# A change to a kernel

A Trainium2 kernel in raw Bass. Each change is traced through the code before it is run; then its result is given, and at the end why.

## The inputs

From the reference program:

~~~python
kernel_name = 'mk_decoder_postln_d1_seqx_r8_e1b203'
~~~

The reference program's inputs, by name, type and shape:

~~~text
x: float32 [1, 1024, 128]
ctx_1024: float32 [1, 6404, 128]
mask_SxS2_ik0: int32 [1024, 6404]
L0_attn_Wq: float32 [128, 128]
L0_attn_bq: float32 [128]
L0_attn_Wk: float32 [128, 8]
L0_attn_bk: float32 [8]
L0_attn_Wv: float32 [128, 8]
L0_attn_bv: float32 [8]
L0_attn_Wo: float32 [128, 128]
L0_attn_bo: float32 [128]
L0_xattn_Wq: float32 [128, 128]
L0_xattn_bq: float32 [128]
L0_xattn_Wk: float32 [128, 128]
L0_xattn_bk: float32 [128]
L0_xattn_Wv: float32 [128, 128]
L0_xattn_bv: float32 [128]
L0_xattn_Wo: float32 [128, 128]
L0_xattn_bo: float32 [128]
L0_ffn_router_w: float32 [8, 128]
L0_ffn_router_b: float32 [8]
L0_ffn_expert_w: float32 [8, 128, 128]
L0_ffn_expert_b: float32 [8, 128]
~~~

## The kernel

This version passes the check below. Parts that the changes do not touch are left out, as marked.

~~~python
from contextlib import ExitStack
from functools import partial
import concourse.bass as bass
from concourse import mybir
F32 = mybir.dt.float32
BF16 = mybir.dt.bfloat16
I32 = mybir.dt.int32
U8 = mybir.dt.uint8
ALU = mybir.AluOpType
ACT = mybir.ActivationFunctionType
AX = mybir.AxisListType
ds = bass.ds
P = 128
D = 128
Q = 1024
QT = Q // P
HEADS = 16
DH = D // HEADS
GH = 2
NG = HEADS // GH
KEYS = 6404
PAIR = 256
NP = -(-KEYS // PAIR)
KPAD = NP * PAIR
FRONT = KPAD - KEYS
NB = KPAD // P
SELF_PAIRS = Q // PAIR
MIN_PAIRS = 3
SPLIT = 3
SROWS = SPLIT * SPLIT * DH
PEN = SROWS
MAXROW = SROWS + 1
KR = MAXROW + SPLIT
CH = GH * PAIR // P
NBANK = GH * QT * PAIR // 512
E = 8
EPS = 1e-5
SCALE = float(DH) ** -0.5
PENALTY = -(2.0 ** 100)
VW = DH + 1
def decoder_layer(nc, t, out):
    ctx = ExitStack()
    with ctx:
        def sb(name, shape, dt=F32):
            return ctx.enter_context(nc.sbuf_tensor(name, shape, dt))
        def ps(name, shape):
            return ctx.enter_context(nc.psum_tensor(name, shape, F32))
        def sem(name):
            return ctx.enter_context(nc.semaphore(name))
        def dram(name, shape, dt):
            return nc.dram_tensor(name, shape, dt, kind="Internal").ap()
# ... lines 52 to 67 left out
        Kx = sb("Kx", [P, 3, GH, KPAD], BF16)
        prob = sb("prob", [P, CH, Q])
        Vs = sb("Vs", [P, Q // P, VW])
        Vx = sb("Vx", [P, NB, HEADS, VW])
        vst = sb("vst", [P, 2, GH, VW])
        real = sb("real", [P, NB])
        ctxs = sb("ctxs", [P, PAIR])
# ... lines 75 to 85 left out
        mxp = sb("mxp", [GH * QT, SPLIT, P], BF16)
        osb = sb("osb", [P, 512])
        rden = sb("rden", [P, 4, 2 * GH])
        attn = sb("attn", [P, QT, D])
# ... lines 90 to 105 left out
        coefT = sb("coefT", [E, P])
        qf, qr = prob[:, 0, :], prob[:, 1, :]
        qp = prob[:, 2:4, :].bitcast(BF16)[:, :, :].rearrange("p a q -> p (a q)")[:, 0:SPLIT * Q] \
            .rearrange("p (a q) -> p a q", a=SPLIT)
        aT = prob[:, 0, :]
        kp8 = [m_[0:DH, h * 4:h * 4 + 4, :].rearrange("p a b -> p (a b)") for m_, h in ((grow, 0), (grow, 1), (gcol, 0))]
        kf8 = gint[0:DH, 0:4, :].rearrange("p a b -> p (a b)").bitcast(F32)
# ... lines 113 to 123 left out
        ST = [ps(f"ST{n}", [P, Q]) for n in range(2)]
        SR = [ps(f"SR{n}", [P, 512]) for n in range(2)]
        O = ps("O", [P, 512])
        M = ps("M", [P, 512])
# ... lines 128 to 139 left out
        def S(name):
            return sems[name]
        block = ctx.enter_context(nc.Block())
        def kstack(a, g, rows, hh, start, size):
            if a == "s":
                return Kself[0:rows, ds(start, size)]
            return Kx[0:rows, g % 3, hh, ds(start, size)]
        def loop(eng, start, end):
            if isinstance(end, int):
                yield from range(start, end)
            else:
                with eng.Fori(start, end) as i:
                    yield i
        def at(eng, value):
            return value if isinstance(value, int) else eng.snap(value)
        def wait_count(eng, semaphore, value):
            eng.wait_ge(semaphore, value)
            eng.sem_inc(S("passed"), 1)
        def pe_attention(pe, a, n, n1, general):
            rows_r = SROWS if a == "s" else SROWS + 1
            def row_bank(g, U, i, j):
                pe.wait_ge(S(a + "_row_free"), U * NBANK + (j + 1))
                hh = j // (NBANK // GH)
                for r in range(2):
                    qt = 2 * (j % (NBANK // GH)) + r
                    o = SR[j % 2][:, r * PAIR:(r + 1) * PAIR]
                    mm = nc.tensor.matmul(o, Qs[0:rows_r, GH * g + hh, qt * P:(qt + 1) * P],
                                          kstack(a, g, rows_r, hh, i * PAIR, PAIR),
                                          start=True, stop=not general, skip_group_check=True)
                    if general:
                        mm = nc.tensor.matmul(o, penI[:, :], grow[:, qt, :], start=False, stop=True,
                                              skip_group_check=True)
                mm.then_inc(S(a + "_row_ready"), 1)
            def row_begin(U):
                if general:
                    pe.wait_ge(S("grow_ready"), U + 1)
            def row_end():
                if general:
                    pe.drain().then_inc(S("grow_free"), 1)
            def column(g, T, i, c):
                b, hh = c // GH, c % GH
                pe.wait_ge(S(a + "_exp"), T * CH + (c + 1))
                if general and c == 0:
                    pe.wait_ge(S("gcol_ready"), T + 1)
                for half in range(2):
                    mm = nc.tensor.matmul(ST[c % 2][:, half * 512:(half + 1) * 512],
                                          kstack(a, g, KR, hh, i * PAIR + b * P, P),
                                          Qs[0:KR, GH * g + hh, half * 512:(half + 1) * 512],
                                          start=True, stop=not general, skip_group_check=True)
                    if general:
                        for qt in range(4 * half, 4 * half + 4):
                            mm = nc.tensor.matmul(ST[c % 2][:, qt * P:(qt + 1) * P],
                                                  gcol[:, qt, b * P:(b + 1) * P], penI[:, :],
                                                  start=False, stop=(qt % 4 == 3),
                                                  skip_group_check=True)
                mm.then_inc(S(a + "_col_ready"), 1)
                if general and c == CH - 1:
                    pe.drain().then_inc(S("gcol_free"), 1)
            def values(T, i, b, back=0):
                pe.wait_ge(S(a + "_exp"), T * CH + (GH * b + GH + 2 - CH * back))
                if a == "x":
                    pe.wait_ge(S("v_staged"), T * 2 + (b + 1 - 2 * back))
                for hh in range(GH):
                    for half in range(2):
                        r = 32 * (2 * hh + half)
                        v = Vs[:, 2 * i + b, :] if a == "s" else vst[:, b, hh, :]
                        mm = nc.tensor.matmul(O[r:r + VW, :], v,
                                              prob[:, GH * b + hh, half * 512:(half + 1) * 512],
                                              start=False, stop=False, skip_group_check=True)
                mm.then_inc(S(a + "_pv"), 1)
            def clear_o(g):
                if g:
                    pe.wait_ge(S(a + "_o_copied"), g)
                nc.tensor.matmul(O[:, :], zrow[:, 0:P], zrow[:, :], start=True, stop=False,
                                 skip_group_check=True)
            def max_turn(g):
                pe.wait_ge(S(a + "_mx"), n1 * (g + 1))
                if g >= 2:
                    pe.wait_ge(S(a + "_normed"), g - 1)
                nc.tensor.transpose(M[0:GH * QT, 0:P], mx[:, g % 2, :], ident[:, :]) \
                    .then_inc(S(a + "_mx_turned"), 1)
            def o_turn(g):
                pe.wait_ge(S(a + "_o_copied"), g + 1)
                pe.wait_ge(S(a + "_mx_copied"), min(g + 2, NG))
                for t_ in range(4):
                    mm = nc.tensor.transpose(M[:, t_ * P:(t_ + 1) * P], osb[:, t_ * P:(t_ + 1) * P],
                                             ident[:, :])
                mm.then_inc(S(a + "_o_turned"), 1)
            def loaded(g):
                if a == "x":
                    pe.wait_ge(S(f"kx_in{g % 3}"), n * (4 * 16 * (g // 3 + 1)))
            loaded(0)
            row_begin(0)
            for j in range(NBANK):
                row_bank(0, 0, 0, j)
            row_end()
            for i in loop(pe, 1, n):
                row_begin(i)
                for j in range(NBANK):
                    row_bank(0, i, i, j)
                row_end()
            loaded(1)
            row_begin(n)
            for j in range(NBANK):
                row_bank(1, n, 0, j)
                if j == 1:
                    max_turn(0)
            row_end()
            for g in range(NG):
                rows = g + 1 < NG
                T0 = at(pe, n * g)
                pe.wait_ge(S(f"{a}_max_in{g % 2}"), 16 * SPLIT * (g // 2 + 1))
                U0 = at(pe, T0 + n + 1)
                if rows:
                    row_begin(U0)
                column(g, T0, 0, 0)
                if rows:
                    row_bank(g + 1, U0, 1, 0), row_bank(g + 1, U0, 1, 1)
                column(g, T0, 0, 1)
                if rows:
                    row_bank(g + 1, U0, 1, 2), row_bank(g + 1, U0, 1, 3)
                column(g, T0, 0, 2)
                clear_o(g)
                if rows:
                    row_bank(g + 1, U0, 1, 4), row_bank(g + 1, U0, 1, 5)
                if g:
                    o_turn(g - 1)
                column(g, T0, 0, 3)
                if rows:
                    row_bank(g + 1, U0, 1, 6), row_bank(g + 1, U0, 1, 7)
                    row_end()
                values(T0, 0, 0)
                for i in loop(pe, 1, n1):
                    T = at(pe, T0 + i)
                    U = at(pe, T + n + 1)
                    if rows:
                        row_begin(U)
                    column(g, T, i, 0)
                    if rows:
                        row_bank(g + 1, U, i + 1, 0), row_bank(g + 1, U, i + 1, 1)
                    column(g, T, i, 1)
                    if rows:
                        row_bank(g + 1, U, i + 1, 2), row_bank(g + 1, U, i + 1, 3)
                    values(T, i - 1 if a == "s" else None, 1, back=1)
                    column(g, T, i, 2)
                    if rows:
                        row_bank(g + 1, U, i + 1, 4), row_bank(g + 1, U, i + 1, 5)
                    column(g, T, i, 3)
                    if rows:
                        row_bank(g + 1, U, i + 1, 6), row_bank(g + 1, U, i + 1, 7)
                        row_end()
                    values(T, i, 0)
                more = g + 2 < NG
                T = at(pe, T0 + n1)
                U = at(pe, T + n + 1)
                if more:
                    loaded(g + 2)
                    row_begin(U)
                column(g, T, n1, 0)
                if more:
                    row_bank(g + 2, U, 0, 0), row_bank(g + 2, U, 0, 1)
                column(g, T, n1, 1)
                if rows:
                    max_turn(g + 1)
                values(T, n1 - 1 if a == "s" else None, 1, back=1)
                column(g, T, n1, 2)
                if more:
                    row_bank(g + 2, U, 0, 2), row_bank(g + 2, U, 0, 3)
                column(g, T, n1, 3)
                if more:
                    row_bank(g + 2, U, 0, 4), row_bank(g + 2, U, 0, 5)
                values(T, n1, 0)
                if more:
                    row_bank(g + 2, U, 0, 6), row_bank(g + 2, U, 0, 7)
                    row_end()
                values(T, n1, 1)
            o_turn(NG - 1)
        def act_attention(act, a, n):
            with act.Fori(0, n * NG) as T:
                for c in range(CH):
                    act.wait_ge(S(a + "_col_ready"), T * CH + (c + 1))
                    if c % GH == 0:
                        act.wait_ge(S(a + "_pv"), T * 2 + (c // GH + 1))
                    nc.scalar.activation(prob[:, c, :], ST[c % 2][:, :], ACT.Exp).then_inc(S(a + "_exp"), 1)
        def dve_attention(dve, a, n, n1):
            parts = [0]
            def row_max(g, U, j, first):
                dve.wait_ge(S(a + "_row_ready"), U * NBANK + (j + 1))
                o = mx[:, g % 2, 2 * j:2 * j + 2] if first else mxt[:, 2 * j:2 * j + 2]
                nc.vector.tensor_reduce(o, SR[j % 2][:, :].rearrange("p (r k) -> p r k", r=2), AX.X,
                                        ALU.max).then_inc(S(a + "_row_free"), 1)
            def row_later(g, U, updates):
                for j in range(NBANK):
                    row_max(g, U, j, False)
                dve.wait_ge(S(a + "_row_free"), U * NBANK + (NBANK + 2))
                nc.vector.tensor_tensor(mx[:, g % 2, :], mx[:, g % 2, :], mxt[:, :], ALU.max) \
                    .then_inc(S(a + "_mx"), 1)
                (dve.wait_ge if a == "s" else partial(wait_count, dve))(S(a + "_mx"), updates)
            def split_max(g):
                def chain(ins):
                    parts[0] += 1
                    ins.then_inc(S(a + "_mx_chain"), 1)
                    dve.wait_ge(S(a + "_mx_chain"), parts[0])
                dve.wait_ge(S(a + "_mx_turned"), g + 1)
                if g:
                    dve.wait_ge(S(f"{a}_max_in{(g - 1) % 2}"), 16 * SPLIT * ((g - 1) // 2 + 1))
                nc.vector.tensor_scalar(negm[:, :], M[0:GH * QT, 0:P], -1.0, None, ALU.mult) \
                    .then_inc(S(a + "_mx_copied"), 1)
                dve.wait_ge(S(a + "_mx_copied"), g + 1)
                chain(nc.vector.tensor_copy(mxp[:, 0, :], negm[:, :]))
                chain(nc.vector.tensor_tensor(negr[:, :], negm[:, :], mxp[:, 0, :], ALU.subtract))
                chain(nc.vector.tensor_copy(mxp[:, 1, :], negr[:, :]))
                chain(nc.vector.tensor_tensor(negm[:, :], negr[:, :], mxp[:, 1, :], ALU.subtract))
                nc.vector.tensor_copy(mxp[:, 2, :], negm[:, :]).then_inc(S(a + "_mx_parts"), 1)
                dve.wait_ge(S(a + "_mx_parts"), g + 1)
            def copy_o(g):
                dve.wait_ge(S(a + "_pv"), n * (2 * (g + 1)) + 2)
                nc.vector.tensor_copy(osb[:, :], O[:, :]).then_inc(S(a + "_o_copied"), 1)
            def normalise(g):
                dve.wait_ge(S(a + "_o_turned"), g + 1)
                o = M[:, :].rearrange("p (t h f r) -> p t h f r", t=4, h=GH, f=2)
                nc.vector.reciprocal(rden[:, :, :], M[:, :].rearrange("p (t s r) -> p t s r", t=4, s=4)
                                     [:, :, :, DH]).then_inc(S(a + "_rden"), 1)
                dve.wait_ge(S(a + "_rden"), g + 1)
                rd = rden[:, :, :].rearrange("p t (h f) -> p t h f", h=GH)
                for hh in range(GH):
                    for half in range(2):
                        h0 = (GH * g + hh) * DH
                        ins = nc.vector.tensor_tensor(
                            attn[:, 4 * half:4 * half + 4, h0:h0 + DH], o[:, :, hh, half, 0:DH],
                            rd[:, :, hh, half].unsqueeze(2).to_broadcast([P, 4, DH]), ALU.mult)
                ins.then_inc(S(a + "_normed"), 1)
            dve.sem_inc(S(a + "_row_free"), 2)
            for j in range(NBANK):
                row_max(0, 0, j, True)
            for i in loop(dve, 1, n):
                row_later(0, i, i)
            for j in range(NBANK):
                row_max(1, n, j, True)
                if j == 1:
                    split_max(0)
            for g in range(NG):
                T0 = at(dve, n * g)
                done = at(dve, n1 * (g + 1))
                if g:
                    copy_o(g - 1)
                if g + 1 < NG:
                    row_later(g + 1, at(dve, T0 + n + 1), done + 1)
                if g:
                    normalise(g - 1)
                if g + 1 < NG:
                    for i in loop(dve, 1, n1):
                        row_later(g + 1, at(dve, T0 + n + 1 + i), done + 1 + i)
                    U = at(dve, T0 + n + n)
                    for j in range(NBANK):
                        if g + 2 < NG:
                            row_max(g + 2, U, j, True)
                        if j == 1:
                            split_max(g + 1)
            copy_o(NG - 1)
            normalise(NG - 1)
        def sp_max_rows(sp, a, g):
            sp.wait_ge(S(a + "_mx_parts"), g + 1)
            for k in range(SPLIT):
                sp.dma_start(Qs[MAXROW + k:MAXROW + k + 1, GH * g:GH * (g + 1), :]
                             .rearrange("o h (t f) -> o (h t) f", f=P),
                             mxp[:, k, :]).then_inc(S(f"{a}_max_in{g % 2}"), 16)
        def split3(e, src, rest, parts, chain):
            chain(e.tensor_copy(parts[0], src))
            chain(e.tensor_tensor(rest, src, parts[0], ALU.subtract))
            chain(e.tensor_copy(parts[1], rest))
            chain(e.tensor_tensor(src, rest, parts[1], ALU.subtract))
            chain(e.tensor_copy(parts[2], src))
        def chainer(eng, name):
            n_ = [0]
            def chain(ins):
                n_[0] += 1
                ins.then_inc(S(name), 1)
                eng.wait_ge(S(name), n_[0])
            return chain
        @block.sync
        def _(sp):
            def load(dst, src, name):
                sp.dma_start(dst, src).then_inc(S(name), 16)
# ... lines 424 to 447 left out
            def stack_q(a):
                base = {"s": 0, "x": 1}[a]
                for k in range(SPLIT):
                    sp.wait_ge(S(a + "_q_parts"), 2 * k + 1)
                    load(qd[k], qp[:, k, :], "q_out")
                sp.wait_ge(S("q_out"), 48 * (base + 1))
                for k in range(SPLIT):
                    for b in range(SPLIT):
                        r = (k * SPLIT + b) * DH
                        load(Qs[r:r + DH, :, :], qd[k].rearrange("(h d) q -> d h q", d=DH), a + "_q_in")
# ... lines 458 to 462 left out
            for k in range(SPLIT):
                load(Kself[k * SPLIT * DH:(k + 1) * SPLIT * DH, :], ksd[:, :], "k_in")
            for g in range(NG):
                sp_max_rows(sp, "s", g)
            sp.wait_ge(S("steered"), 1)
# ... lines 468 to 470 left out
            load(tail[0, :].rearrange("(a b) -> a b", a=NB), penr[:, :], "krow")
            with sp.Fori(0, n) as i:
                p = sp.snap(nc.s_assert_within(p0 + i, 0, NP - 1))
                wait_count(sp, S("x_v_ready"), i)
# ... lines 475 to 482 left out
            def load_k(g):
                if g >= 3:
                    wait_count(sp, S("x_pv"), n * (2 * (g - 2)) + 2)
                with sp.Fori(0, n) as i:
                    p = sp.snap(nc.s_assert_within(p0 + i, 0, NP - 1))
                    for k in range(SPLIT):
# ... lines 489 to 496 left out
            for g in range(3):
                load_k(g)
            for g in range(NG):
                sp_max_rows(sp, "x", g)
                if g >= 1 and g + 2 < NG:
                    load_k(g + 2)
            sp.wait_ge(S("x_normed"), NG)
            load(bo[:, :], t["bo_x"].rearrange("(o f) -> o f", o=1).to_broadcast([P, D]), "bo2")
            load(we, t["we"].rearrange("d (e o) -> d e o", e=E), "bo2")
# ... lines 506 to 510 left out
        def _(pool):
# ... lines 512 to 527 left out
            split3(g_, kf8, kr8, [kp8[b] for b in range(SPLIT)], ch)
            half = KPAD // 4
            def load_mask(q):
                if q >= 2:
                    pool.wait_ge(S("mask_used"), 4 * (q - 1))
                pool.dma_start(maskI[q % 2], t["mask"][q * P:(q + 1) * P, :]).then_inc(S(f"mask_in{q % 2}"), 16)
            load_mask(0)
            load_mask(1)
            for q in range(QT):
                pool.wait_ge(S(f"mask_in{q % 2}"), 16 * (q // 2 + 1))
                dst = acc8 if q == 0 else dead8
                for c in range(4):
                    w = slice(c * half, (c + 1) * half)
                    g_.tensor_scalar(dst[:, w], maskI[q % 2][:, w], 0.0, None, ALU.is_equal) \
                        .then_inc(S("mask_used"), 1)
                pool.wait_ge(S("mask_used"), 4 * (q + 1))
# ... lines 544 to 559 left out
                def ch(ins):
                    k[0] += 1
                    ins.then_inc(S("x_k_parts"), 1)
                    wait_count(pool, S("x_k_parts"), c5 + k[0])
                split3(g_, kf[:, :], kr[:, :], [kp[:, b, :] for b in range(SPLIT)], ch)
            def stage_v(g, T, i, b):
                wait_count(pool, S("x_pv"), T * 2 + (b + 1))
                g_.tensor_copy(vst[:, b, :, :], Vx[:, ds(i * 2 + b, 1), GH * g:GH * (g + 1), :]
                               .rearrange("p o h d -> p (o h) d")).then_inc(S("v_staged"), 1)
            def gen_fetch(dst, view, U, i):
                wait_count(pool, S(view + "_free"), U + 1)
                pool.dma_start(gint[:, :, :], t["mask"].rearrange("(t p) k -> p t k", p=P)
                               [:, :, ds(i * PAIR, PAIR)]).then_inc(S(view + "_in"), 16)
                wait_count(pool, S(view + "_in"), U * 16 + 16)
                g_.tensor_scalar(dst[:, :, :], gint[:, :, :], 0.0, None, ALU.is_equal) \
                    .then_inc(S(view + "_ready"), 1)
                wait_count(pool, S(view + "_ready"), U + 1)
            def stream(gen):
                if gen:
# ... lines 579 to 582 left out
                    gen_fetch(grow, "grow", n, 0)
                def step(g, T, i, gr, ir):
                    if gen:
                        gen_fetch(gcol, "gcol", T, i)
                        if gr < NG:
                            gen_fetch(grow, "grow", pool.snap(T + n + 1), ir)
                    stage_v(g, T, i, 0)
                    stage_v(g, T, i, 1)
                for g in range(NG):
                    T0 = at(pool, n * g)
                    with pool.Fori(0, n1) as i:
                        step(g, pool.snap(T0 + i), i, g + 1, i + 1)
                    step(g, pool.snap(T0 + n1), n1, g + 2, 0)
            wait_count(pool, S("vx_made"), n * 4)
            with pool.If(general == 1):
                stream(True)
            with pool.Else():
                stream(False)
        def layer_norm(dve, a, chain):
            for q in range(QT):
                dve.wait_ge(S(a + "_res"), q + 1)
                chain(nc.vector.bn_stats(stat[:, q, :], x[:, q, :]))
                nc.vector.bn_aggr(mv[:, q, :], stat[:, q, :]).then_inc(S(a + "_var"), 1)
            dve.wait_ge(S(a + "_std"), 1)
            chain(nc.vector.reciprocal(rstd[:, :], rstd[:, :]))
        @block.vector
        def _(dve):
            v = nc.vector
            ch = chainer(dve, "dve_chain")
            v.memset(Kself[64:96, :], 1.0).then_inc(S("cst"), 1)
            v.memset(Qs[64:96, :, :], 1.0).then_inc(S("cst"), 1)
            v.memset(Vs[:, :, :], 1.0).then_inc(S("vs_ones"), 1)
            def scaled_q(a, bq):
                dve.wait_ge(S(a + "_q_ready"), 1)
                dve.wait_ge(S("in_x" if a == "s" else "in_w"), 16 * (7 if a == "s" else 14))
                ch(v.tensor_scalar(qf, ST[0][:, :], bq[:, 0:1], SCALE, ALU.add, ALU.mult))
                n_ = [0]
                def c2(ins):
                    n_[0] += 1
                    ins.then_inc(S(a + "_q_parts"), 1)
                    dve.wait_ge(S(a + "_q_parts"), n_[0])
                split3(v, qf, qr, [qp[:, b, :] for b in range(SPLIT)], c2)
            dve.wait_ge(S("s_k_ready"), 1)
            v.tensor_scalar(kf8, ST[1][0:DH, :], bk_s[:, 0:1], None, ALU.add).then_inc(S("s_k_ev"), 1)
            scaled_q("s", bq_s)
            dve.wait_ge(S("s_v_ready"), 1)
            dve.wait_ge(S("vs_ones"), 1)
            v.tensor_tensor(Vs[:, :, 0:DH], M[:, 0:QT * DH].rearrange("p (b d) -> p b d", d=DH),
                            bv_s[:, :].unsqueeze(1).to_broadcast([P, QT, DH]), ALU.add) \
                .then_inc(S("vs_made"), 1)
# ... lines 633 to 650 left out
            ch(v.tensor_copy(cnt[:, :], M[:, 0:NB]))
            ch(v.tensor_scalar(lp[:, 0:NB], cnt[:, :], float(Q), None, ALU.is_lt))
            v.scalar_tensor_tensor(out=lp[:, NB:2 * NB], in0=cnt[:, :], scalar=0.0, in1=lp[:, 0:NB],
                                   op0=ALU.is_gt, op1=ALU.mult).then_inc(S("flags"), 1)
            dve.wait_ge(S("flag_sums"), 1)
            ch(v.tensor_reduce(sm[:, 0, :], M[:, 64:64 + NB].rearrange("p (k b) -> p k b", b=2), AX.X, ALU.max))
            ch(v.tensor_reduce(sc1[:, 1:2], M[:, 64 + NB:64 + 2 * NB], AX.X, ALU.max))
            ch(v.tensor_scalar(sm[:, 0, :], sm[:, 0, :], 0.0, None, ALU.is_gt))
            dve.wait_ge(S("in_w"), 16 * 14)
            ch(v.tensor_tensor(sm[:, 1, :], sm[:, 0, :], down[:, :], ALU.mult))
            ch(v.tensor_reduce(sc1[:, 2:3], sm[:, 1, :], AX.X, ALU.max))
            ch(v.tensor_scalar(sc1[:, 3:4], sc1[:, 2:3], 0.0, None, ALU.is_equal))
            ch(v.tensor_scalar(sc1[:, 4:5], sc1[:, 1:2], 0.0, None, ALU.is_gt))
            ch(v.tensor_tensor(sc1[:, 5:6], sc1[:, 3:4], sc1[:, 4:5], ALU.max))
            ch(v.tensor_scalar(sc1[:, 6:7], sc1[:, 5:6], float(NP), None, ALU.mult))
            ch(v.tensor_tensor(sc1[:, 6:7], sc1[:, 6:7], sc1[:, 2:3], ALU.max))
            ch(v.tensor_scalar(sc1[:, 6:7], sc1[:, 6:7], float(MIN_PAIRS), None, ALU.max))
            ch(v.tensor_scalar(sc1[:, 7:8], sc1[:, 6:7], -1.0, float(NP), ALU.mult, ALU.add))
            ch(v.tensor_copy(steer[0:1, 0:1], sc1[0:1, 7:8]))
            ch(v.tensor_copy(steer[0:1, 1:2], sc1[0:1, 6:7]))
            ch(v.tensor_scalar(steer[0:1, 3:4], sc1[0:1, 6:7], -1.0, None, ALU.add))
            v.tensor_copy(steer[0:1, 2:3], sc1[0:1, 5:6]).then_inc(S("steered"), 1)
            ch(v.tensor_scalar(sc1[:, 0:1], sc1[:, 5:6], -PENALTY, PENALTY, ALU.mult, ALU.add))
# ... lines 674 to 676 left out
            n = dve.snap(dve.value_load(steer[0:1, 1:2], min_val=MIN_PAIRS, max_val=NP))
            n1 = dve.snap(dve.value_load(steer[0:1, 3:4], min_val=MIN_PAIRS - 1, max_val=NP - 1))
            p0 = dve.snap(dve.value_load(steer[0:1, 0:1], min_val=0, max_val=NP - MIN_PAIRS))
            with dve.Fori(0, n) as i:
                dve.wait_ge(S("x_k_ready"), i + 1)
                dve.wait_ge(S("x_k_parts"), i * 5)
                v.tensor_scalar(kf[:, :], ST[0][:, 0:PAIR], bk_x[:, 0:1], None, ALU.add).then_inc(S("x_k_ev"), 1)
                dve.wait_ge(S("x_v_ready"), i + 1)
                for b in range(2):
# ... lines 686 to 690 left out
                    v.tensor_scalar(dst[:, :, 0:DH], vf[:, b, :].rearrange("p (h d) -> p h d", d=DH),
                                    real[:, ds(blk, 1)], None, ALU.mult).then_inc(S("vx_made"), 1)
                    v.tensor_copy(dst[:, :, DH:DH + 1], real[:, ds(blk, 1)].unsqueeze(1)
                                  .to_broadcast([P, HEADS, 1])).then_inc(S("vx_made"), 1)
                dve.wait_ge(S("vx_made"), i * 4 + 4)
            project_out("s")
            scaled_q("x", bq_x)
            dve_attention(dve, "x", n, n1)
            project_out("x")
            dve.wait_ge(S("logits"), 1)
            L = M[:, 0:QT * E].rearrange("p (t e) -> p t e", e=E)
            def bc(a):
                return a.unsqueeze(2).to_broadcast([P, QT, E])
# ... lines 704 to 718 left out
                v.tensor_copy(coefT[:, :], M[0:E, 128:128 + P]).then_inc(S("coefT_copied"), 1)
                dve.wait_ge(S("y_all"), q + 1)
                dve.wait_ge(S("y_bias"), q + 1)
                ch(v.tensor_tensor(x[:, q, :], x[:, q, :], M[:, 256:256 + D], ALU.add))
                for e in range(E):
                    ins = v.scalar_tensor_tensor(out=x[:, q, :], in0=ST[q % 2][:, e * D:(e + 1) * D],
                                                 scalar=lg[:, 5, q, e:e + 1], in1=x[:, q, :],
                                                 op0=ALU.mult, op1=ALU.add)
                    if e + 1 < E:
                        ch(ins)
                ins.then_inc(S("f_res"), 1)
            layer_norm(dve, "f", ch)
            for q in range(QT):
                v.tensor_scalar(attn[:, q, :], x[:, q, :], mv[:, q, 0:1], rstd[:, q:q + 1],
                                ALU.subtract, ALU.mult).then_inc(S("out_done"), 1)
        @block.scalar
        def _(act):
            def std(a):
                act.wait_ge(S(a + "_var"), QT)
                act.wait_ge(S("cst"), 8)
                nc.scalar.activation(rstd[:, :], mv[:, :, 1], ACT.Sqrt, bias=eps[:, 0:1]).then_inc(S(a + "_std"), 1)
            act.sem_inc(S("s_exp"), 2)
            act_attention(act, "s", SELF_PAIRS)
            std("s")
            act.wait_ge(S("steered"), 1)
            n = act.snap(act.value_load(steer[0:1, 1:2], min_val=MIN_PAIRS, max_val=NP))
            act.sem_inc(S("x_exp"), 2)
            act_attention(act, "x", n)
            std("x")
            act.wait_ge(S("shifted"), 1)
            nc.scalar.activation(lg[:, 2], lg[:, 1], ACT.Exp).then_inc(S("router_exp"), 1)
            std("f")
        @block.tensor
        def _(pe):
            mmul = nc.tensor.matmul
            pe.wait_ge(S("in_x"), 16 * 7)
            for h in range(2):
                mm = mmul(ST[1][0:DH, h * 512:(h + 1) * 512], wk_s[:, :], xT[:, h * 512:(h + 1) * 512],
                          start=True, stop=True)
            mm.then_inc(S("s_k_ready"), 1)
            def project_q(a, w):
                for h in range(2):
                    mm = mmul(ST[0][:, h * 512:(h + 1) * 512], w[:, :], xT[:, h * 512:(h + 1) * 512],
                              start=True, stop=True)
                mm.then_inc(S(a + "_q_ready"), 1)
            project_q("s", wq_s)
            for b in range(Q // P):
                mm = mmul(M[:, b * DH:(b + 1) * DH], xT[:, b * P:(b + 1) * P], wv_s[:, :], start=True, stop=True)
            mm.then_inc(S("s_v_ready"), 1)
            pe.wait_ge(S("cst"), 8)
            pe.wait_ge(S("in_w"), 16 * 14)
# ... lines 770 to 775 left out
            pe.sem_inc(S("s_pv"), 2)
            pe_attention(pe, "s", SELF_PAIRS, SELF_PAIRS - 1, False)
            pe.wait_ge(S("s_normed"), NG)
            pe.wait_ge(S("mask_counts"), 1)
            for j in range(NB):
                mm = mmul(M[:, j:j + 1], acc[:, j * P:(j + 1) * P], ones[:, 0:1], start=True, stop=True)
            mm.then_inc(S("counted"), 1)
            pe.wait_ge(S("flags"), 1)
            mmul(M[:, 64:64 + 2 * NB], ones[:, :], lp[:, :], start=True, stop=True)
            nc.tensor.transpose(M[0:NB, 192:192 + P], cnt[:, :], ident[:, :]).then_inc(S("flag_sums"), 1)
            pe.wait_ge(S("steered"), 1)
            n = pe.snap(pe.value_load(steer[0:1, 1:2], min_val=MIN_PAIRS, max_val=NP))
            n1 = pe.snap(pe.value_load(steer[0:1, 3:4], min_val=MIN_PAIRS - 1, max_val=NP - 1))
            general = pe.snap(pe.value_load(steer[0:1, 2:3], min_val=0, max_val=1))
            with pe.Fori(0, n) as i:
                pe.wait_ge(S("ctx_in"), i * 16 + 16)
                pe.wait_ge(S("vx_made"), i * 4)
                mmul(ST[0][:, 0:PAIR], wk_x[:, :], ctxs[:, :], start=True, stop=True).then_inc(S("x_k_ready"), 1)
                for b in range(2):
                    mm = mmul(ST[1][:, b * D:(b + 1) * D], ctxs[:, b * P:(b + 1) * P], wv_x[:, :],
                              start=True, stop=True)
                mm.then_inc(S("x_v_ready"), 1)
            def project_out(a, w):
                pe.wait_ge(S(a + "_normed"), NG)
                if a == "s":
                    pe.wait_ge(S("vx_made"), n * 4)
                for q in range(QT):
                    mm = nc.tensor.transpose(ST[0][:, q * P:(q + 1) * P], attn[:, q, :], ident[:, :])
                mm.then_inc(S(a + "_aT"), 1)
                pe.wait_ge(S(a + "_aT_copied"), 1)
                for q in range(QT):
                    mm = mmul(ST[1][:, q * D:(q + 1) * D], aT[:, q * P:(q + 1) * P], w[:, :], start=True, stop=True)
                    if q % 4 == 3:
                        mm.then_inc(S(a + "_y"), 1)
                pe.wait_ge(S(a + "_x"), QT)
                for q in range(QT):
                    mm = nc.tensor.transpose(ST[0][:, q * P:(q + 1) * P], x[:, q, :], ident[:, :])
                mm.then_inc(S(a + "_xT"), 1)
                pe.wait_ge(S(a + "_xT_copied"), 1)
            project_out("s", wo_s)
# ... lines 816 to 818 left out
            pe.sem_inc(S("x_pv"), 2)
            with pe.If(general == 1):
                pe_attention(pe, "x", n, n1, True)
            with pe.Else():
                pe_attention(pe, "x", n, n1, False)
            project_out("x", wo_x)
            for q in range(QT):
                mm = mmul(M[:, q * E:(q + 1) * E], xT[:, q * P:(q + 1) * P], wr[:, :], start=True, stop=True)
            mm.then_inc(S("logits"), 1)
            pe.wait_ge(S("bo2"), 32)
            for q in range(QT):
                if q >= 2:
                    pe.wait_ge(S("f_res"), q - 1)
                for h in range(2):
                    mm = mmul(ST[q % 2][:, h * 512:(h + 1) * 512], xT[:, q * P:(q + 1) * P],
                              we[:, 4 * h:4 * h + 4, :].rearrange("p e o -> p (e o)"), start=True, stop=True)
                mm.then_inc(S("y_all"), 1)
                pe.wait_ge(S("coef"), 1)
                if q:
                    pe.wait_ge(S("f_res"), q)
                nc.tensor.transpose(M[0:E, 128:128 + P], lg[:, 5, q, :], ident[:, :]).then_inc(S("coefT"), 1)
                pe.wait_ge(S("coefT_copied"), q + 1)
                mmul(M[:, 256:256 + D], coefT[:, :], be[:, :], start=True, stop=True).then_inc(S("y_bias"), 1)
def kernel(**inputs):
    import numpy as np
    import concourse.bacc as bacc
    from concourse.bass_utils import run_bass_kernel_spmd
    a = {k: np.asarray(v) for k, v in inputs.items()}
# ... lines 847 to 858 left out
    }
    nc = bacc.Bacc("TRN2", target_bir_lowering=False, num_devices=1)
    arrays, t = {}, {}
    for name, v in laid.items():
        v = np.ascontiguousarray(v)
        arrays["in_" + name] = v
        t[name] = nc.dram_tensor("in_" + name, v.shape, mybir.dt.from_np(v.dtype), kind="ExternalInput").ap()
    out = nc.dram_tensor("out_0", (Q, D), F32, kind="ExternalOutput").ap()
# ... lines 867 to 870 left out
~~~

## The check

Each version is built for the chip and then run in the instruction-level simulator with its race detector on. The run must end, and the outputs must be finite and agree with the reference within bounds. A version can fail by a data race, a semaphore race, a deadlock, NaN or inf, wrong values, a read of memory that it has not written, or a refusal by the build. The simulator fills memory that was never written with NaN and refuses most reads of bytes that still belong to an earlier tile. The race detector takes semaphore waits and drains, with what follows from them, as order. Queue order serves between TensorE's matmuls and transposes, except in the row-tile case below; on another engine it does not order a compute instruction's write after an earlier compute instruction's read, whatever the distance. It also counts as data races, when nothing orders them, two engines on one PSUM bank and 32-partition quadrant, reads included; two matmuls from different row tiles of one tiling mode into one bank and quadrant; and two Pool instructions in which different Q7 cores both read or both write the same 16 partitions, the cores being counted from each operand's start partition. A wait on an engine's compute instruction covers its earlier compute instructions. Most reads of SBUF or PSUM bytes last written under another tensor's name are refused, padding included.

## Change 1, to the kernel above

~~~diff
--- before.py
+++ after.py
@@ -195,18 +195,18 @@
                 mm.then_inc(S(a + "_col_ready"), 1)
                 if general and c == CH - 1:
                     pe.drain().then_inc(S("gcol_free"), 1)
-            def values(T, i, b, back=0):
-                pe.wait_ge(S(a + "_exp"), T * CH + (GH * b + GH + 2 - CH * back))
-                if a == "x":
+            def values(T, i, b, hh, back=0):
+                pe.wait_ge(S(a + "_exp"), T * CH + (GH * b + hh + 3 - CH * back))
+                if a == "x" and hh == 0:
                     pe.wait_ge(S("v_staged"), T * 2 + (b + 1 - 2 * back))
-                for hh in range(GH):
-                    for half in range(2):
-                        r = 32 * (2 * hh + half)
-                        v = Vs[:, 2 * i + b, :] if a == "s" else vst[:, b, hh, :]
-                        mm = nc.tensor.matmul(O[r:r + VW, :], v,
-                                              prob[:, GH * b + hh, half * 512:(half + 1) * 512],
-                                              start=False, stop=False, skip_group_check=True)
-                mm.then_inc(S(a + "_pv"), 1)
+                for half in range(2):
+                    r = 32 * (2 * hh + half)
+                    v = Vs[:, 2 * i + b, :] if a == "s" else vst[:, b, hh, :]
+                    mm = nc.tensor.matmul(O[r:r + VW, :], v,
+                                          prob[:, GH * b + hh, half * 512:(half + 1) * 512],
+                                          start=False, stop=False, skip_group_check=True)
+                if hh == GH - 1:
+                    mm.then_inc(S(a + "_pv"), 1)
             def clear_o(g):
                 if g:
                     pe.wait_ge(S(a + "_o_copied"), g)
@@ -214,6 +214,8 @@
                                  skip_group_check=True)
             def max_turn(g):
                 pe.wait_ge(S(a + "_mx"), n1 * (g + 1))
+                if g:
+                    pe.wait_ge(S(a + "_mx_copied"), g)
                 if g >= 2:
                     pe.wait_ge(S(a + "_normed"), g - 1)
                 nc.tensor.transpose(M[0:GH * QT, 0:P], mx[:, g % 2, :], ident[:, :]) \
@@ -221,6 +223,8 @@
             def o_turn(g):
                 pe.wait_ge(S(a + "_o_copied"), g + 1)
                 pe.wait_ge(S(a + "_mx_copied"), min(g + 2, NG))
+                if g:
+                    pe.wait_ge(S(a + "_normed"), g)
                 for t_ in range(4):
                     mm = nc.tensor.transpose(M[:, t_ * P:(t_ + 1) * P], osb[:, t_ * P:(t_ + 1) * P],
                                              ident[:, :])
@@ -245,82 +249,67 @@
                 if j == 1:
                     max_turn(0)
             row_end()
+            def step(g, T, i, rg, ri, first=False, last=False):
+                U = at(pe, T + n + 1) if rg < NG else None
+                def rows(j):
+                    if rg < NG:
+                        row_bank(rg, U, ri, j)
+                def before(hh):
+                    if not (first and g == 0):
+                        values(T, (i - 1) % n if a == "s" else None, 1, hh, back=1)
+                if rg < NG:
+                    row_begin(U)
+                rows(0)
+                if first:
+                    before(0), rows(1), before(1), rows(2)
+                    pe.wait_ge(S(f"{a}_max_in{g % 2}"), 16 * SPLIT * (g // 2 + 1))
+                    column(g, T, i, 0), rows(3), column(g, T, i, 1)
+                else:
+                    column(g, T, i, 0), rows(1), before(0), rows(2)
+                    if last and g + 1 < NG:
+                        max_turn(g + 1)
+                    column(g, T, i, 1), rows(3), before(1)
+                rows(4), column(g, T, i, 2)
+                if first:
+                    clear_o(g)
+                rows(5), values(T, i, 0, 0), rows(6)
+                if first and g:
+                    o_turn(g - 1)
+                column(g, T, i, 3), rows(7)
+                if rg < NG:
+                    row_end()
+                values(T, i, 0, 1)
             for g in range(NG):
-                rows = g + 1 < NG
                 T0 = at(pe, n * g)
-                pe.wait_ge(S(f"{a}_max_in{g % 2}"), 16 * SPLIT * (g // 2 + 1))
-                U0 = at(pe, T0 + n + 1)
-                if rows:
-                    row_begin(U0)
-                column(g, T0, 0, 0)
-                if rows:
-                    row_bank(g + 1, U0, 1, 0), row_bank(g + 1, U0, 1, 1)
-                column(g, T0, 0, 1)
-                if rows:
-                    row_bank(g + 1, U0, 1, 2), row_bank(g + 1, U0, 1, 3)
-                column(g, T0, 0, 2)
-                clear_o(g)
-                if rows:
-                    row_bank(g + 1, U0, 1, 4), row_bank(g + 1, U0, 1, 5)
-                if g:
-                    o_turn(g - 1)
-                column(g, T0, 0, 3)
-                if rows:
-                    row_bank(g + 1, U0, 1, 6), row_bank(g + 1, U0, 1, 7)
-                    row_end()
-                values(T0, 0, 0)
+                step(g, T0, 0, g + 1, 1, first=True)
                 for i in loop(pe, 1, n1):
-                    T = at(pe, T0 + i)
-                    U = at(pe, T + n + 1)
-                    if rows:
-                        row_begin(U)
-                    column(g, T, i, 0)
-                    if rows:
-                        row_bank(g + 1, U, i + 1, 0), row_bank(g + 1, U, i + 1, 1)
-                    column(g, T, i, 1)
-                    if rows:
-                        row_bank(g + 1, U, i + 1, 2), row_bank(g + 1, U, i + 1, 3)
-                    values(T, i - 1 if a == "s" else None, 1, back=1)
-                    column(g, T, i, 2)
-                    if rows:
-                        row_bank(g + 1, U, i + 1, 4), row_bank(g + 1, U, i + 1, 5)
-                    column(g, T, i, 3)
-                    if rows:
-                        row_bank(g + 1, U, i + 1, 6), row_bank(g + 1, U, i + 1, 7)
-                        row_end()
-                    values(T, i, 0)
-                more = g + 2 < NG
-                T = at(pe, T0 + n1)
-                U = at(pe, T + n + 1)
-                if more:
+                    step(g, at(pe, T0 + i), i, g + 1, i + 1)
+                if g + 2 < NG:
                     loaded(g + 2)
-                    row_begin(U)
-                column(g, T, n1, 0)
-                if more:
-                    row_bank(g + 2, U, 0, 0), row_bank(g + 2, U, 0, 1)
-                column(g, T, n1, 1)
-                if rows:
-                    max_turn(g + 1)
-                values(T, n1 - 1 if a == "s" else None, 1, back=1)
-                column(g, T, n1, 2)
-                if more:
-                    row_bank(g + 2, U, 0, 2), row_bank(g + 2, U, 0, 3)
-                column(g, T, n1, 3)
-                if more:
-                    row_bank(g + 2, U, 0, 4), row_bank(g + 2, U, 0, 5)
-                values(T, n1, 0)
-                if more:
-                    row_bank(g + 2, U, 0, 6), row_bank(g + 2, U, 0, 7)
-                    row_end()
-                values(T, n1, 1)
+                step(g, at(pe, T0 + n1), n1, g + 2, 0, last=True)
+            for hh in range(GH):
+                values(at(pe, n * NG), n1 if a == "s" else None, 1, hh, back=1)
             o_turn(NG - 1)
         def act_attention(act, a, n):
-            with act.Fori(0, n * NG) as T:
+            def step(T):
                 for c in range(CH):
                     act.wait_ge(S(a + "_col_ready"), T * CH + (c + 1))
                     if c % GH == 0:
                         act.wait_ge(S(a + "_pv"), T * 2 + (c // GH + 1))
                     nc.scalar.activation(prob[:, c, :], ST[c % 2][:, :], ACT.Exp).then_inc(S(a + "_exp"), 1)
+            def copy_o(g):
+                act.wait_ge(S(a + "_pv"), n * (2 * (g + 1)) + 2)
+                if g:
+                    act.wait_ge(S(a + "_o_turned"), g)
+                nc.scalar.copy(osb[:, :], O[:, :]).then_inc(S(a + "_o_copied"), 1)
+            for g in range(NG):
+                T0 = at(act, n * g)
+                if g:
+                    copy_o(g - 1)
+                step(T0)
+                with act.Fori(1, n) as i:
+                    step(at(act, T0 + i))
+            copy_o(NG - 1)
         def dve_attention(dve, a, n, n1):
             parts = [0]
             def row_max(g, U, j, first):
@@ -352,9 +341,6 @@
                 chain(nc.vector.tensor_tensor(negm[:, :], negr[:, :], mxp[:, 1, :], ALU.subtract))
                 nc.vector.tensor_copy(mxp[:, 2, :], negm[:, :]).then_inc(S(a + "_mx_parts"), 1)
                 dve.wait_ge(S(a + "_mx_parts"), g + 1)
-            def copy_o(g):
-                dve.wait_ge(S(a + "_pv"), n * (2 * (g + 1)) + 2)
-                nc.vector.tensor_copy(osb[:, :], O[:, :]).then_inc(S(a + "_o_copied"), 1)
             def normalise(g):
                 dve.wait_ge(S(a + "_o_turned"), g + 1)
                 o = M[:, :].rearrange("p (t h f r) -> p t h f r", t=4, h=GH, f=2)
@@ -381,8 +367,6 @@
             for g in range(NG):
                 T0 = at(dve, n * g)
                 done = at(dve, n1 * (g + 1))
-                if g:
-                    copy_o(g - 1)
                 if g + 1 < NG:
                     row_later(g + 1, at(dve, T0 + n + 1), done + 1)
                 if g:
@@ -394,9 +378,8 @@
                     for j in range(NBANK):
                         if g + 2 < NG:
                             row_max(g + 2, U, j, True)
-                        if j == 1:
+                        if j == 2:
                             split_max(g + 1)
-            copy_o(NG - 1)
             normalise(NG - 1)
         def sp_max_rows(sp, a, g):
             sp.wait_ge(S(a + "_mx_parts"), g + 1)
@@ -737,11 +720,13 @@
                 act.wait_ge(S(a + "_var"), QT)
                 act.wait_ge(S("cst"), 8)
                 nc.scalar.activation(rstd[:, :], mv[:, :, 1], ACT.Sqrt, bias=eps[:, 0:1]).then_inc(S(a + "_std"), 1)
+            act.preload_act_table(ACT.Exp)
             act.sem_inc(S("s_exp"), 2)
             act_attention(act, "s", SELF_PAIRS)
             std("s")
             act.wait_ge(S("steered"), 1)
             n = act.snap(act.value_load(steer[0:1, 1:2], min_val=MIN_PAIRS, max_val=NP))
+            act.preload_act_table(ACT.Exp)
             act.sem_inc(S("x_exp"), 2)
             act_attention(act, "x", n)
             std("x")
~~~

### Trace

1. The diff, hunk by hunk.
 - `values` takes `hh`: one head per call, O partitions 64hh and 64hh+32, `_pv` incremented only at `hh == GH - 1`.
 - `max_turn` and `o_turn` gain waits on `_mx_copied` and `_normed` (bank M).
 - The PE main loop becomes `step`. It reorders rows, columns and values, and the last `b=1` values move into the next group.
 - `act_attention` is unrolled by group and takes over `copy_o` (reads O, writes `osb`).
 - DVE loses `copy_o`, and the later `split_max` moves from `j == 1` to `j == 2`.
 - Two `preload_act_table(ACT.Exp)` calls are added.

2. Does each `values` wait cover its own chunk? `_exp` is preset to 2, so the exponential of chunk c at trip T brings it to 4T+c+3. The new wait `T * CH + (GH * b + hh + 3 - CH * back)` gives 4T+3 for b=0, hh=0 and 4T+4 for hh=1. With b=1, back=1 it gives 4T+1 and 4T+2, which are chunks 2 and 3 of T-1. Each is exactly the needed chunk.

3. Does `_pv` still mean both heads? It goes up once per (T,b), on the hh=1 matmul, reaching 2T+b+3. ACT waits 2T+1 before prob chunk 0, which is `values(T-1, b=0)` complete, and 2T+2 before chunk 2, which is `values(T-1, b=1)` complete. Chunks 1 and 3 follow those waits. Pool's `stage_v` waits the same numbers before overwriting `vst[:, b]`. The staging wait made only at `hh == 0` precedes hh=1 on the same PE queue, and matmuls run there in program order.

4. A middle trip, T=5. PE issues column 0 (exp ≥ 21, chunk 2 of T=4), `before(0)` (21), column 1 (22), `before(1)` (22, pv becomes 12), column 2 (23), `values(5,..,0,0)` (23), column 3 (24), `values(5,..,0,1)` (24, pv becomes 13). ACT chunk 0 needs col_ready 21 and pv 11; chunk 2 needs col_ready 23 and pv 12. Column 2 is issued after `before(1)`, and exp 23 needs only chunk 0. No cycle here.

5. The first step of group 0 skips `before`. `clear_o(0)` comes after column 2 and before `values(T, i, 0, 0)`, so the first accumulation meets a cleared bank. For "s", trip 0 of a later group uses `(0 - 1) % 4 = 3`, so `Vs[:, 7]`, the right block of the preceding group. The final call uses T=n·NG, i=n1=3, with the same block.

6. The group boundary and O. In group g≥1, `before(0)` and `before(1)` end the old group, bringing pv to 2T0+2. ACT's `copy_o(g-1)` waits `n * (2 * g) + 2`, the same number, then copies O. PE then issues columns 0 and 1, needing exp 4T0+1 and 4T0+2, both from the old group; column 2 needs 4T0+3, which ACT produces after the copy. `clear_o(g)` waits `_o_copied >= g`. ACT's read of O and PE's next write are thus ordered in both directions.

7. Could `osb` be overwritten while being transposed? `if g: act.wait_ge(S(a + "_o_turned"), g)` makes copy g follow `o_turn(g-1)`. For "x", copy 0 has no such wait, but ACT has passed `steered`; that follows PE's `s_normed` wait and hence the last "s" `o_turn`. Ordered.

8. Bank M. The write sequence is max_turn(0), max_turn(1), o_turn(0), max_turn(2), o_turn(1). max_turn(1) needs the read by split_max(0): the new `_mx_copied >= 1`. o_turn(0) needs split_max(1): `_mx_copied >= 2`. max_turn(2) needs normalise(0): `_normed >= 1`. o_turn(1) needs `_mx_copied >= 3` and `_normed >= 1`. `_normed` sits on normalise's last instruction, and a wait covers the earlier ones. o_turn(7) asks `min(9, 8) = 8`, which is attainable.

9. Does moving `split_max` to j=2 stall DVE against PE? In the last step PE issues rows 0, 1 and 2, then `max_turn(g + 1)`. Row 2 needs row_free for row 0 only. DVE takes rows 0 to 2, then waits `_mx_turned`. PE row 4 needs row 2's maximum, already taken. max_turn(g+1) needs `_mx >= n1*(g+2)`, completed by DVE beforehand, and `_normed >= g`, from normalise(g-1) earlier in that iteration. The three row maxima write `mx[:, g % 2]`, whose transpose DVE awaited in split_max(g). For g=6 no rows exist and both sides still turn group 7. The initial split_max(0) stays at j=1, matching PE.

10. normalise(g-1) follows `row_later`, which needs rows 0 to 7 of the first step; `o_turn(g-1)` lies before row 7 on PE. It needs `_o_copied >= g`, `_mx_copied >= g+1` and `_normed >= g-1`, none of which depends on row 7. DVE's removed `copy_o` took away only a `_pv` wait; the remaining normalise reads M behind `_o_turned`.

11. The moved `max_in` wait still stands before column 0. `row_bank` reads rows 0 to SROWS at most (row 72), while the maximum rows start at 73, so rows issued earlier touch none of them. SP's `load_k(3)` waits pv 2n+2, which `before(1)` supplies before PE reaches `loaded(3)` at the end of group 1. Part of `load_k` is left out; its printed pv wait protects the slot last used by group 0.

12. The general branch. `row_begin(U)` at group start needs Pool to have passed stage_v(T-1,1), hence pv 2T, given by values(T-2,1) in step T-1. `gcol` fetch T follows column 3's drain of T-1. The deferred values(T-1,1) need v_staged 2T, which comes earlier on Pool. Some of `stream` is left out; the printed `step` gives no cycle. For n=3 the steps are T0, one loop trip, and n1=2; first and last remain distinct.

13. Operands. `nc.scalar.copy(osb, O)` reads PSUM and writes fp32 SBUF, 512 columns; per the Trainium skill's ScalarE page, copy functions are in every table set, so Exp's set serves. O is wholly written by the zero matmul, so `osb` has no unwritten lane. ACT's `T0 + i` is snapped through `at`. The Trainium skill does not say how `preload_act_table` is checked; it names a valid function and touches no tensor. No new semaphore names appear.

14. Weighing: no printed line leaves a hazard open. The riskiest new access is ACT's read of O at the group boundary; it is closed by `act.wait_ge(S(a + "_pv"), n * (2 * (g + 1)) + 2)` on one side and `clear_o`'s `_o_copied` wait on the other. The forecast is that the version passes, with small residual doubt over builder handling of the preload and the mixed int-register sum.

Verdict before the run: it passes the check (chance of passing: 85 in 100).

### Result

The version passed the check.

## Why change 1 passed

A near version failed with a data race:

~~~text
PsumBankConflict: PSUM bank conflict (core 0): PE WRITE(M) and the earlier DVE READ(M) both use PSUM bank 7, partitions 0-31, and nothing orders them: the earlier instruction is DVE instruction #374 and engine PE is only synchronized with DVE instructions through #369.
Prior Instruction I-3295 : DVE TensorTensor out=[dt.float32@attn_set+616:[[1024, 128], [128, 4], [1, 8]]] in=[dt.float32@M_set+96:[[512, 128], [128, 4], [1, 8]], dt.float32@rden_set+3:[[16, 128], [4, 4], [0, 8]]] op=AluOpType.mult  update:S[s_normed]++1
[cut]
~~~

From that version to this one:

~~~diff
--- before.py
+++ after.py
@@ -224,4 +224,6 @@
                 pe.wait_ge(S(a + "_o_copied"), g + 1)
                 pe.wait_ge(S(a + "_mx_copied"), min(g + 2, NG))
+                if g:
+                    pe.wait_ge(S(a + "_normed"), g)
                 for t_ in range(4):
                     mm = nc.tensor.transpose(M[:, t_ * P:(t_ + 1) * P], osb[:, t_ * P:(t_ + 1) * P],
~~~

The weakest place is bank M at the final `o_turn(NG - 1)`. The change takes `copy_o` off DVE and gives it to ACT.

Before, `copy_o(NG - 1)` stood after `normalise(6)` on DVE. A wait on an engine's compute instruction covers its earlier compute instructions, so `_o_copied` at 8 also ordered normalise(6)'s reads of M before PE's transposes. On ACT that count says nothing of normalise(6).

For g = 1 to 6 the preceding `max_turn(g + 1)` still waits `_normed >= g`. There is no max_turn(8): max_turn(7) asks only `_normed >= 6`, and `_mx_copied >= 8` comes from split_max(7), before normalise(6) on DVE. The added `pe.wait_ge(S(a + "_normed"), g)` asks 7 and closes this.

The near version lacked it. Its message names a DVE read of `M_set+96` that updates `s_normed` and writes `attn_set+616`. Since 616 = 4*128 + 104 and 104 = 13*8, this is head 13, hh=1, half=1, g=6. The printed part does not identify the PE instruction further; by the code it is o_turn(7), the only write of M that PE makes between o_turn(6), which normalise(6) awaits, and its own wait for `s_normed` at NG.

The deciding rule, in the check, is that two engines may not touch one bank and quadrant when nothing orders them; on the Trainium skill's PSUM page, it is that they may not touch them at once. That page has it as a chip error too; a chip run of this version is not run.

The trace in hindsight. Step 8 decided it, by pairing the writes of M with `_normed` and `_mx_copied`, but only partly. It worked o_turn(1), where max_turn(2) already supplies `_normed >= 1`, and for o_turn(7) checked only that `min(9, 8) = 8` is attainable. The one trip where the new wait is indispensable, `_normed >= 7`, was not worked out. Step 10 is false where it says that the removed `copy_o` took away only a `_pv` wait: it also took away the DVE order that `_o_copied` used to carry to PE, which the near version shows was needed. Step 12 leaned partly on left-out lines of `stream`, step 11 on `load_k`, and step 13 left the preload's build check open. The pass settles that the build accepts the preload; it does not show which paths beyond the checked inputs ran.

To carry over. When a copy moves to another engine, list what its semaphore also proved about earlier work on the old engine. Test each waiter on the last trip too, where a neighbouring wait may no longer occur.
